# A change to a kernel

A Trainium2 kernel in raw Bass. Each change is traced through the code before it is run; then its result is given, and at the end why.

## The inputs

The reference program's inputs, by name, type and shape:

~~~text
x: float32 [128, 32, 128]
cond_1024: float32 [128, 128]
L0_cond_Wx: float32 [128, 128]
L0_cond_Wh: float32 [128, 128]
L0_cond_b: float32 [128]
L0_ffn_w_gate: float32 [384, 128]
L0_ffn_w_up: float32 [384, 128]
L0_ffn_w_down: float32 [128, 384]
~~~

## The kernel

This version passes the check below.

~~~python
import math
from contextlib import ExitStack
import numpy as np
import concourse.bass as bass
from concourse import mybir
F32 = mybir.dt.float32
F32R = mybir.dt.float32r
ALU = mybir.AluOpType
ACT = mybir.ActivationFunctionType
AX = mybir.AxisListType
P = 128
EXACT = 11
GRID = 2.0 ** -19
GRID_BIAS = 1.5 * 2.0 ** 23 * GRID
COND_SCALE = 8.0
Q4 = 4
RING = 8
TANH_CLAMP = 7.99881172180175781
TANH_SMALL = 0.0004
TANH_NUM = [-2.76076847742355e-16, 2.00018790482477e-13, -8.60467152213735e-11,
            5.12229709037114e-08, 1.48572235717979e-05, 6.37261928875436e-04,
            4.89352455891786e-03]
TANH_DEN = [1.19825839466702e-06, 1.18534705686654e-04, 2.26843463243900e-03,
            4.89352518554385e-03]
ROUND_BIAS = 1.5 * 2.0 ** 23
SETUP_ZEROED = 8
SETUP_DONE = SETUP_ZEROED + 4 + 2 * 7 + 2 * 7 + 2
HALF = P // 2
def top_bits(v):
    m, e = math.frexp(v)
    return math.ldexp(round(m * 4096), e - 12)
NUM0 = float(np.float32(TANH_NUM[0]))
NUM0_PARTS = (top_bits(NUM0), NUM0 - top_bits(NUM0))
TAIL_PAIRS = 10 + 5 + 2 * 11 + 12 + 2 * 14 + 18
def exact_steps(nc, x_sb, hsT, ident, x, cond, Wx, Wh, b):
    with ExitStack() as ctx:
        def sb(name, shape, dt=F32):
            return ctx.enter_context(nc.sbuf_tensor(name, shape, dt))
        def psum(name, shape):
            return ctx.enter_context(nc.psum_tensor(name, shape, F32))
        def sem(name):
            return ctx.enter_context(nc.semaphore(name))
        products = [psum(f"products{i}", [P, 2, Q4, P]) for i in range(2)]
        split_T = psum("split_T", [P, 2, 4, P])
        state_T = psum("state_T", [P, 512])
        moving = [sb(f"moving{c}", [P, 4, 32, P], F32R) for c in range(2)]
        st_all = [sb(f"st_all{c}", [P, 4, P], F32R) for c in range(2)]
        st_hh = [sb(f"st_hh{c}", [P, 4, P], F32R) for c in range(2)]
        st_ll = [sb(f"st_ll{c}", [P, 4, P], F32R) for c in range(2)]
        st_hl = [sb(f"st_hl{c}", [P, 4, P], F32R) for c in range(2)]
        bias_in = sb("bias_in", [P, P], F32R)
        bias_out = sb("bias_out", [P, P], F32R)
        ones = sb("ones", [P, 1, P], F32R)
        x_now = sb("x_now", [P, 4, 2, 64], F32R)
        h_split = sb("h_split", [P, 4, 2, 64], F32R)
        p1 = [sb(f"p1_{i}", [P, 2, Q4, P]) for i in range(2)]
        H = sb("H", [P, RING, 2, P])
        H_moved = sb("H_moved", [P, 2, P])
        A = sb("A", [P, 2, P])
        low = sb("low", [P, 2, P])
        r = sb("r", [P, 2, P])
        shift = [sb(f"shift{i}", [P, 2, P]) for i in range(2)]
        h_now = sb("h_now", [P, P])
        b_rows = sb("b_rows", [P, P])
        hscale = sb("hscale", [P, 2])
        spare = [EXACT + 1]
        def in_spare(shape):
            slots = math.prod(shape[1:]) // P
            v = hsT[:, spare[0]:spare[0] + slots, :].rearrange("p a n -> p (a n)")
            spare[0] += slots
            assert spare[0] <= hsT.shape[1]
            if len(shape) == 4:
                return v.rearrange("p (a b n) -> p a b n", a=shape[1], b=shape[2])
            return v.rearrange("p (a b c d n) -> p a b c d n", a=shape[1], b=shape[2], c=shape[3], d=shape[4])
        sq, small, poly, prod, rsum, back = (in_spare([P, 2, 2, HALF]) for _ in range(6))
        cross = in_spare([P, 2, 2, 2, 2, HALF])
        sq_split, poly_split = (H[:, k:k + 2, :, :].bitcast(F32R).rearrange("p a s (l n) -> p a s l n", l=2)
                                for k in (1, 3))
        err = H[:, 5, :, :].rearrange("p a (l n) -> p a l n", l=2)
        z, zc = H[:, 6, 0, :], H[:, 6, 1, :]
        coef = sb("coef", [P, 7, 2])
        w_piece = [H[:, 2 * c:2 * c + 2, :, :].bitcast(F32R).rearrange("p a b h -> p (a b) h") for c in range(2)]
        mask = sb("mask", [P, 32])
        x_in, cond_in, w_in, b_in = sem("x_in"), sem("cond_in"), sem("w_in"), sem("b_in")
        mask_ready = sem("mask_ready")
        setup_done = sem("setup_done")
        act_setup = sem("act_setup")
        split_ready = sem("split_ready")
        x_high = sem("x_high")
        x_low = sem("x_low")
        transposed = sem("transposed")
        stationary_ready = sem("stationary_ready")
        state_stored = sem("state_stored")
        p1_ready = sem("p1_ready")
        p1_copied = sem("p1_copied")
        p2_ready = sem("p2_ready")
        grid_sum = sem("grid_sum")
        moved = sem("moved")
        low_done = sem("low_done")
        rounded = sem("rounded")
        carried = sem("carried")
        shift_made = sem("shift_made")
        shifted = sem("shifted")
        tanh_op = sem("tanh_op")
        LINKS = P
        BLOCKS = LINKS // RING
        QUADS = LINKS // Q4
        CREDIT = RING
        SHIFTS = BLOCKS + 3
        block = ctx.enter_context(nc.Block())
        @block.sync
        def _(sp):
            sp.dma_start(x_sb[:, :, :], x).then_inc(x_in, 16)
            sp.dma_start(h_now[:, :], cond).then_inc(cond_in, 16)
            for c, W in enumerate((Wx, Wh)):
                for q in range(4):
                    sp.dma_start(p1[c][32 * q:32 * q + 32, 0, :, :],
                                 W.rearrange("(g j) h -> j g h", j=32)).then_inc(w_in, 16)
            sp.dma_start(b_rows[:, :], b.partition_broadcast(P)).then_inc(b_in, 16)
        @block.gpsimd
        def _(pool):
            nc.gpsimd.memset(mask[:, :], 0.0).then_inc(mask_ready, 1)
            nc.gpsimd.memset(ident[:, :], 0.0).then_inc(mask_ready, 1)
            pool.wait_ge(mask_ready, 2)
            for q in range(4):
                nc.gpsimd.affine_select(out=mask[32 * q:32 * q + 32, :], in_=mask[32 * q:32 * q + 32, :],
                                        compare_op=ALU.not_equal, fill=1.0, base=0, pattern=[[-1, 32]],
                                        channel_multiplier=1).then_inc(mask_ready, 1)
                pool.wait_ge(mask_ready, q + 3)
            nc.gpsimd.affine_select(out=ident[:, :], in_=ident[:, :], compare_op=ALU.not_equal, fill=1.0,
                                    base=0, pattern=[[-1, P]], channel_multiplier=1).then_inc(mask_ready, 1)
            pool.wait_ge(x_in, 16)
            pool.wait_ge(setup_done, SETUP_DONE)
            with pool.Fori(0, EXACT) as t:
                pool.wait_ge(x_high, t + 1)
                nc.gpsimd.tensor_tensor(x_now[:, :, :, 32:64], x_sb[:, bass.ds(t, 1), :]
                                        .rearrange("p t (g j) -> p g t j", j=32).broadcast_to([P, 4, 2, 32]),
                                        x_now[:, :, :, 0:32].bitcast(F32), ALU.subtract).then_inc(x_low, 1)
                pool.wait_ge(carried, 2 * CREDIT + t * (2 * LINKS))
                pool.wait_ge(shift_made, t * SHIFTS + 3)
                nc.gpsimd.tensor_tensor(H[:, RING - 1, :, :], shift[0][:, :, :], shift[0][:, :, :],
                                        ALU.add).then_inc(moved, 1)
                with pool.Fori(0, BLOCKS // 2) as i:
                    for half in range(2):
                        pool.wait_ge(shift_made, t * SHIFTS + i * 2 + (half + 3))
                        pool.wait_ge(moved, t * (BLOCKS + 1) + i * 2 + (half + 1))
                        pool.wait_ge(grid_sum, CREDIT + t * LINKS + i * (2 * RING) + half * RING)
                        nc.gpsimd.tensor_tensor(H_moved[:, :, :], H[:, RING - 1, :, :], shift[1 - half][:, :, :],
                                                ALU.add).then_inc(moved, 1)
                        for m in range(RING):
                            k = i * (2 * RING) + (half * RING + m)
                            if m % Q4 == 0:
                                pool.wait_ge(p1_copied, t * QUADS + i * 4 + (2 * half + m // Q4 + 1))
                            pool.wait_ge(carried, t * (2 * LINKS) + k * 2 + 2)
                            if m == 0:
                                pool.wait_ge(moved, t * (BLOCKS + 1) + i * 2 + (half + 2))
                            else:
                                pool.wait_ge(grid_sum, CREDIT + t * LINKS + k)
                            nc.gpsimd.tensor_tensor(
                                H[:, m, :, :], H_moved[:, :, :] if m == 0 else H[:, m - 1, :, :],
                                p1[m // Q4][:, :, m % Q4, :], ALU.add).then_inc(grid_sum, 1)
        @block.scalar
        def _(act):
            act.wait_ge(x_in, 16)
            act.wait_ge(setup_done, SETUP_DONE)
            with act.Fori(0, EXACT) as t:
                nc.scalar.copy(x_now[:, :, :, 0:32], x_sb[:, bass.ds(t, 1), :]
                               .rearrange("p t (g j) -> p g t j", j=32).broadcast_to([P, 4, 2, 32])).then_inc(x_high, 1)
                act.wait_ge(transposed, t + 1)
                for c in range(2):
                    nc.scalar.copy(st_all[c][:, :, :], split_T[:, c, :, :])
                    nc.scalar.mul(st_hh[c][0:32, :, :], split_T[0:32, c, :, :], -1.0)
                    nc.scalar.mul(st_ll[c][32:64, :, :], split_T[32:64, c, :, :], -1.0)
                    nc.scalar.mul(st_hl[c][64:128, :, :], split_T[64:128, c, :, :], -1.0) \
                        .then_inc(stationary_ready, 1)
                nc.scalar.copy(hsT[:, bass.ds(t, 1), :], state_T[:, 0:P].rearrange("p (a n) -> p a n", a=1)) \
                    .then_inc(state_stored, 1)
                with act.Fori(0, BLOCKS) as i:
                    for u in range(2):
                        act.wait_ge(p1_ready, t * QUADS + i * 2 + (u + 1))
                        act.wait_ge(grid_sum, t * LINKS + i * RING + (u * Q4 + Q4))
                        nc.scalar.copy(p1[u][:, :, :, :], products[u][:, :, :, :]).then_inc(p1_copied, 1)
            act.wait_ge(transposed, EXACT + 1)
            nc.scalar.copy(hsT[:, EXACT, :], state_T[:, 0:P]).then_inc(state_stored, 1)
        @block.tensor
        def _(pe):
            ones_quad = ones[:, :, :].broadcast_to([P, Q4, P])
            def transpose_state():
                nc.tensor.transpose(state_T[:, 0:P], h_now[:, :], ident[:, :]).then_inc(transposed, 1)
            pe.wait_ge(mask_ready, 7)
            pe.wait_ge(setup_done, SETUP_DONE)
            with pe.Fori(0, EXACT) as t:
                pe.wait_ge(split_ready, t * 2 + 2)
                pe.wait_ge(x_low, t + 1)
                for c, split in ((0, x_now), (1, h_split)):
                    for g in range(4):
                        nc.tensor.transpose(split_T[:, c, g, :],
                                            split[:, g, :, :].bitcast(F32).rearrange("p a b -> p (a b)"),
                                            ident[:, :])
                transpose_state()
                for g in range(4):
                    with pe.Fori(0, 4) as i:
                        pe.wait_ge(stationary_ready, t * 2 + 2)
                        for u in range(2):
                            pe.wait_ge(low_done, t * (2 * LINKS) + i * (2 * RING) + 2 * (g * 32 + u * Q4 + Q4))
                            for c in range(2):
                                out = products[u][:, c, :, :]
                                rhs = moving[c][:, g, bass.ds(i * RING + u * Q4, Q4), :]
                                nc.tensor.matmul(out, bias_in[:, :], ones_quad, start=True, stop=False)
                                nc.tensor.matmul(out, st_all[c][:, g, :], rhs, start=False, stop=False)
                                last = nc.tensor.matmul(out, bias_out[:, :], ones_quad, start=False, stop=True)
                            last.then_inc(p1_ready, 1)
                            pe.wait_ge(p1_copied, t * QUADS + i * 2 + (g * 8 + u + 1))
                            for c in range(2):
                                out = products[u][:, c, :, :]
                                rhs = moving[c][:, g, bass.ds(i * RING + u * Q4, Q4), :]
                                for st in (st_hh, st_hl, st_ll):
                                    last = nc.tensor.matmul(out, st[c][:, g, :], rhs, start=False,
                                                            stop=(st is st_ll), skip_group_check=True)
                            last.then_inc(p2_ready, 1)
            pe.wait_ge(split_ready, 2 * EXACT + 2)
            pe.wait_ge(state_stored, EXACT)
            transpose_state()
        @block.vector
        def _(dve):
            n_setup = [0]
            def setup(ins):
                n_setup[0] += 1
                ins.then_inc(setup_done, 1)
                dve.wait_ge(setup_done, n_setup[0])
            def f(ap):
                return ap.bitcast(F32)
            for c in range(2):
                for st in (st_hh, st_hl, st_ll):
                    setup(nc.vector.memset(f(st[c][:, :, :]), 0.0))
            setup(nc.vector.memset(f(bias_in[:, :]), 0.0))
            setup(nc.vector.memset(f(bias_out[:, :]), 0.0))
            assert n_setup[0] == SETUP_ZEROED
            setup(nc.vector.memset(f(bias_in[0:1, :]), GRID_BIAS))
            setup(nc.vector.memset(f(bias_out[0:1, :]), -GRID_BIAS))
            setup(nc.vector.memset(f(ones[:, :, :]), 1.0))
            setup(nc.vector.memset(hscale[:, :], COND_SCALE))
            for j, (a, bb) in enumerate(zip(TANH_NUM, [1.0, 1.0, 1.0] + TANH_DEN)):
                setup(nc.vector.memset(coef[:, j, 0:1], a))
                setup(nc.vector.memset(coef[:, j, 1:2], bb))
            dve.wait_ge(w_in, 16 * 8)
            dve.wait_ge(mask_ready, 7)
            for c in range(2):
                w = p1[c][:, 0, :, :]
                setup(nc.vector.tensor_copy(w_piece[c][:, :, :], w))
                for q in (1, 2):
                    s = slice(32 * q, 32 * q + 32)
                    setup(nc.vector.tensor_tensor(w_piece[c][s, :, :], w[s, :, :],
                                                  f(w_piece[c][s, :, :]), ALU.subtract))
                for g in range(4):
                    setup(nc.vector.tensor_tensor(
                        moving[c][:, g, :, :],
                        f(w_piece[c][:, g, :]).rearrange("p (a h) -> p a h", a=1).broadcast_to([P, 32, P]),
                        mask[:, :].rearrange("p (k a) -> p k a", a=1).broadcast_to([P, 32, P]), ALU.mult))
            dve.wait_ge(cond_in, 16)
            setup(nc.vector.tensor_scalar(h_now[:, :], h_now[:, :], 1.0 / COND_SCALE, None, ALU.mult))
            n_op = [0]
            now = [None]
            cols = [slice(HALF * c, HALF * c + HALF) for c in range(2)]
            def op(make, behind=0):
                for c in range(2):
                    if n_op[0] > behind:
                        dve.wait_ge(tanh_op, now[0] * (2 * TAIL_PAIRS) + 2 * (n_op[0] - behind) + (c - 1))
                    make(c).then_inc(tanh_op, 1)
                n_op[0] += 1
            def twice(v):
                return v.rearrange("p (a n) -> p a n", a=1).broadcast_to([P, 2, HALF])
            def parts(v, c, lanes, axis):
                w = f(v[:, c, :, 0:lanes, :]).rearrange("p s a n -> p s (a n)")
                w = w.rearrange("p (a s) n -> p a s n", a=1) if axis == 1 else w.rearrange("p s (a n) -> p s a n", a=1)
                return w.broadcast_to([P, 2, 2, lanes * HALF])
            def rest_sums(lanes, two_sum=None):
                total = [cross[:, c, 0, 0, 0:lanes, :] for c in range(2)]
                sum_in = (lambda v: op(lambda c: nc.vector.tensor_tensor(total[c], total[c], v(c), ALU.add),
                                       behind=0 if two_sum is None else 1))
                op(lambda c: nc.vector.tensor_tensor(total[c], total[c], back[:, c, 0:lanes, :], ALU.subtract))
                if two_sum is not None:
                    op(lambda c: nc.vector.tensor_tensor(err[:, c, :, :], rsum[:, c, :, :], back[:, c, :, :],
                                                         ALU.subtract), behind=1)
                sum_in(lambda c: cross[:, c, 0, 1, 0:lanes, :])
                if two_sum is not None:
                    op(lambda c: nc.vector.tensor_tensor(err[:, c, :, :], two_sum, err[:, c, :, :],
                                                         ALU.subtract), behind=1)
                sum_in(lambda c: cross[:, c, 1, 0, 0:lanes, :])
                op(lambda c: nc.vector.tensor_tensor(total[c], total[c], cross[:, c, 1, 1, 0:lanes, :], ALU.add))
                if two_sum is not None:
                    op(lambda c: nc.vector.tensor_tensor(total[c], total[c], err[:, c, :, :], ALU.add))
            hv = h_now[:, :].rearrange("p (g a j) -> p g a j", a=1, j=32).broadcast_to([P, 4, 2, 32])
            h_hi, h_lo = h_split[:, :, :, 0:32], h_split[:, :, :, 32:64]
            setup(nc.vector.tensor_copy(h_hi, hv))
            nc.vector.tensor_tensor(h_lo, hv, f(h_hi), ALU.subtract) \
                .then_inc(split_ready, 2)
            assert n_setup[0] == SETUP_DONE
            nc.vector.memset(A[:, :, :], 0.0).then_inc(carried, 2 * CREDIT)
            nc.vector.memset(low[:, :, :], 0.0).then_inc(low_done, 2 * CREDIT)
            nc.vector.memset(r[:, :, :], 0.0).then_inc(grid_sum, CREDIT)
            dve.wait_ge(b_in, 16)
            with dve.Fori(0, EXACT) as t:
                now[0] = t
                n_op[0] = 0
                dve.wait_ge(carried, 2 * CREDIT + t * (2 * LINKS))
                dve.wait_ge(low_done, 2 * CREDIT + t * (2 * LINKS))
                nc.vector.memset(A[:, :, :], 0.0).then_inc(shift_made, 1)
                nc.vector.memset(shift[0][:, :, :], 0.0).then_inc(shift_made, 1)
                nc.vector.memset(shift[1][:, :, :], 0.0).then_inc(shift_made, 1)
                with dve.Fori(0, BLOCKS // 2) as i:
                    for half in range(2):
                        dve.wait_ge(shift_made, t * SHIFTS + i * 2 + (half + 3))
                        dve.wait_ge(carried, 2 * CREDIT + t * (2 * LINKS) + i * (4 * RING) + half * 2 * RING)
                        nc.vector.tensor_tensor(A[:, :, :], A[:, :, :], shift[1 - half][:, :, :],
                                                ALU.subtract).then_inc(shifted, 1)
                        dve.wait_ge(shifted, t * BLOCKS + i * 2 + (half + 1))
                        for m in range(RING):
                            k = i * (2 * RING) + (half * RING + m)
                            if m % Q4 == 0:
                                dve.wait_ge(p2_ready, t * QUADS + i * 4 + (2 * half + m // Q4 + 1))
                            if m == Q4:
                                dve.wait_ge(carried, 2 * CREDIT + t * (2 * LINKS) + k * 2)
                                nc.vector.tensor_scalar(shift[half][:, :, :], A[:, :, :], GRID_BIAS, -GRID_BIAS,
                                                        ALU.add, ALU.add).then_inc(shift_made, 1)
                            for c in range(2):
                                if m:
                                    dve.wait_ge(carried, 2 * CREDIT + t * (2 * LINKS) + k * 2 + (c - 1))
                                nc.vector.tensor_tensor(low[:, c, :], A[:, c, :], products[m // Q4][:, c, m % Q4, :],
                                                        ALU.subtract).then_inc(low_done, 1)
                            dve.wait_ge(grid_sum, CREDIT + t * LINKS + k + 1)
                            for c in range(2):
                                dve.wait_ge(low_done, 2 * CREDIT + t * (2 * LINKS) + k * 2 + (c + 1))
                                nc.vector.tensor_tensor(r[:, c, :], H[:, m, c, :], low[:, c, :],
                                                        ALU.add).then_inc(rounded, 1)
                            for c in range(2):
                                dve.wait_ge(rounded, t * (2 * LINKS) + k * 2 + (c + 1))
                                nc.vector.tensor_tensor(A[:, c, :], r[:, c, :], H[:, m, c, :],
                                                        ALU.subtract).then_inc(carried, 1)
                dve.wait_ge(shift_made, t * SHIFTS + SHIFTS)
                n_op[0] = 0
                op(lambda c: nc.vector.tensor_tensor(zc[:, cols[c]], r[:, 0, cols[c]], b_rows[:, cols[c]], ALU.add))
                op(lambda c: nc.vector.scalar_tensor_tensor(
                    out=z[:, cols[c]], in0=r[:, 1, cols[c]], scalar=hscale[:, c:c + 1], in1=zc[:, cols[c]],
                    op0=ALU.mult, op1=ALU.add))
                op(lambda c: nc.vector.memset(hscale[:, c:c + 1], 1.0))
                op(lambda c: nc.vector.tensor_scalar(zc[:, cols[c]], z[:, cols[c]], -TANH_CLAMP, TANH_CLAMP,
                                                     ALU.max, ALU.min), behind=1)
                op(lambda c: nc.vector.tensor_tensor(sq[:, c, :, :], twice(zc[:, cols[c]]), twice(zc[:, cols[c]]),
                                                     ALU.mult))
                op(lambda c: nc.vector.tensor_copy(sq_split[:, c, 0, :, :], sq[:, c, :, :]))
                op(lambda c: nc.vector.tensor_scalar(prod[:, c, 0, :], sq[:, c, 0, :], TANH_NUM[0], None, ALU.mult),
                   behind=1)
                op(lambda c: nc.vector.tensor_tensor(sq_split[:, c, 1, :, :], sq[:, c, :, :],
                                                     f(sq_split[:, c, 0, :, :]), ALU.subtract), behind=1)
                op(lambda c: nc.vector.tensor_scalar(back[:, c, 0, :], prod[:, c, 0, :], TANH_NUM[1], -TANH_NUM[1],
                                                     ALU.add, ALU.add), behind=1)
                for u in range(2):
                    op(lambda c, u=u: nc.vector.tensor_scalar(cross[:, c, :, u, 0, :], f(sq_split[:, c, :, 0, :]),
                                                              NUM0_PARTS[u], None, ALU.mult), behind=1)
                rest_sums(1)
                op(lambda c: nc.vector.scalar_tensor_tensor(out=poly[:, c, 0, :], in0=prod[:, c, 0, :],
                                                            scalar=TANH_NUM[1], in1=cross[:, c, 0, 0, 0, :],
                                                            op0=ALU.add, op1=ALU.add))
                for j in range(2, 7):
                    lanes = 1 if j < 4 else 2
                    if j == 4:
                        op(lambda c: nc.vector.memset(poly[:, c, 1, :], TANH_DEN[0]))
                    v = [poly[:, c, 0:lanes, :] for c in range(2)]
                    add = coef[:, j, 0:lanes].rearrange("p (a b) -> p a b", b=1).broadcast_to([P, lanes, HALF])
                    op(lambda c: nc.vector.tensor_copy(poly_split[:, c, 0, 0:lanes, :], v[c]))
                    op(lambda c: nc.vector.tensor_tensor(prod[:, c, 0:lanes, :], sq[:, c, 0:lanes, :], v[c],
                                                         ALU.mult), behind=1)
                    op(lambda c: nc.vector.tensor_tensor(poly_split[:, c, 1, 0:lanes, :], v[c],
                                                         f(poly_split[:, c, 0, 0:lanes, :]), ALU.subtract), behind=1)
                    op(lambda c: nc.vector.tensor_tensor(rsum[:, c, 0:lanes, :], prod[:, c, 0:lanes, :], add,
                                                         ALU.add), behind=1)
                    op(lambda c: nc.vector.tensor_tensor(
                        cross[:, c, :, :, 0:lanes, :].rearrange("p s u a n -> p s u (a n)") if lanes == 2
                        else cross[:, c, :, :, 0, :],
                        parts(sq_split, c, lanes, 2), parts(poly_split, c, lanes, 1), ALU.mult), behind=1)
                    op(lambda c: nc.vector.tensor_tensor(back[:, c, 0:lanes, :], rsum[:, c, 0:lanes, :], add,
                                                         ALU.subtract), behind=1)
                    rest_sums(lanes, two_sum=add if j > 4 else None)
                    op(lambda c: nc.vector.tensor_tensor(v[c], rsum[:, c, 0:lanes, :], cross[:, c, 0, 0, 0:lanes, :],
                                                         ALU.add))
                op(lambda c: nc.vector.reciprocal(prod[:, c, 1, :], poly[:, c, 1, :]))
                op(lambda c: nc.vector.tensor_tensor(prod[:, c, 0, :], zc[:, cols[c]], poly[:, c, 0, :], ALU.mult),
                   behind=1)
                op(lambda c: nc.vector.tensor_tensor(poly[:, c, 0, :], prod[:, c, 0, :], prod[:, c, 1, :], ALU.mult))
                op(lambda c: nc.vector.scalar_tensor_tensor(out=small[:, c, 0, :], in0=z[:, cols[c]], scalar=-1.0,
                                                            in1=z[:, cols[c]], op0=ALU.mult, op1=ALU.max), behind=1)
                op(lambda c: nc.vector.tensor_copy(poly_split[:, c, 0, :, :], poly[:, c, :, :]), behind=1)
                op(lambda c: nc.vector.scalar_tensor_tensor(out=small[:, c, 1, :], in0=small[:, c, 0, :],
                                                            scalar=TANH_SMALL, in1=z[:, cols[c]],
                                                            op0=ALU.is_lt, op1=ALU.mult), behind=1)
                op(lambda c: nc.vector.tensor_tensor(poly_split[:, c, 1, :, :], poly[:, c, :, :],
                                                     f(poly_split[:, c, 0, :, :]), ALU.subtract), behind=1)
                op(lambda c: nc.vector.tensor_tensor(
                    cross[:, c, :, :, 0, :],
                    f(poly_split[:, c, :, 0, :]).rearrange("p s (u n) -> p s u n", u=1)
                    .broadcast_to([P, 2, 2, HALF]),
                    f(poly_split[:, c, :, 1, :]).rearrange("p (s u) n -> p s u n", s=1)
                    .broadcast_to([P, 2, 2, HALF]), ALU.mult))
                for n, (s, u) in enumerate(((0, 0), (0, 1), (1, 0), (1, 1))):
                    op(lambda c, n=n, s=s, u=u: nc.vector.tensor_tensor(
                        back[:, c, 0, :], back[:, c, 0, :] if n else prod[:, c, 0, :], cross[:, c, s, u, 0, :],
                        ALU.subtract))
                op(lambda c: nc.vector.tensor_tensor(back[:, c, 0, :], back[:, c, 0, :], prod[:, c, 1, :], ALU.mult))
                op(lambda c: nc.vector.tensor_tensor(back[:, c, 1, :], poly[:, c, 0, :], back[:, c, 0, :], ALU.add))
                op(lambda c: nc.vector.scalar_tensor_tensor(out=back[:, c, 1, :], in0=small[:, c, 0, :],
                                                            scalar=TANH_SMALL, in1=back[:, c, 1, :],
                                                            op0=ALU.is_ge, op1=ALU.mult))
                op(lambda c: nc.vector.tensor_tensor(h_now[:, cols[c]], back[:, c, 1, :], small[:, c, 1, :], ALU.add))
                op(lambda c: nc.vector.tensor_copy(h_hi[:, 2 * c:2 * c + 2], hv[:, 2 * c:2 * c + 2]))
                assert n_op[0] == TAIL_PAIRS, n_op[0]
                for c in range(2):
                    dve.wait_ge(tanh_op, t * (2 * TAIL_PAIRS) + 2 * TAIL_PAIRS + (c - 1))
                    nc.vector.tensor_tensor(h_lo[:, 2 * c:2 * c + 2], hv[:, 2 * c:2 * c + 2],
                                            f(h_hi[:, 2 * c:2 * c + 2]), ALU.subtract).then_inc(split_ready, 1)
def rest(nc, x_sb, hsT, ident, Wx, Wh, b, w_gate, w_up, w_down, out):
    T = 32
    I = w_gate.shape[0]
    M = I // P
    TOK = T * P
    CH = 512
    NCH = TOK // CH
    QMAX = 32767.0
    with ExitStack() as ctx:
        def sb(name, shape, dt=F32):
            return ctx.enter_context(nc.sbuf_tensor(name, shape, dt))
        def psum(name, shape):
            return ctx.enter_context(nc.psum_tensor(name, shape, F32))
        def sem(name):
            return ctx.enter_context(nc.semaphore(name))
        REST = T - EXACT
        wx = sb("wx", [P, P])
        wh = sb("wh", [P, P])
        b_col = sb("b_col", [P, 1])
        b_use = sb("b_use", [P, 1])
        xT = sb("xT", [P, REST, P])
        w_raw = sb("w_raw", [P, 3, M, P])
        w_amax = sb("w_amax", [P, 3, M * 4])
        w_scale = sb("w_scale", [P, 3, M * 4])
        w_inv = sb("w_inv", [P, 3, M * 4])
        wT = sb("wT", [P, 3, M, P])
        up = sb("up", [P, M, TOK])
        gate = sb("gate", [P, M, TOK])
        sig = [sb(f"sig{i}", [P, TOK]) for i in range(2)]
        amax = sb("amax", [P, 5, 2 * M * NCH])
        peak = sb("peak", [P, 5])
        peak_all = sb("peak_all", [P, 5])
        scale = sb("scale", [P, 5])
        inv = sb("inv", [P, 5])
        z_ps = psum("z_ps", [P, 512])
        t_ps = [psum(f"t_ps{i}", [P, 512]) for i in range(2)]
        y_ps = [psum(f"y_ps{i}", [P, 512]) for i in range(4)]
        w_in = sem("w2_in")
        wd_in = sem("wd_in")
        turned = sem("turned")
        turned_out = sem("turned_out")
        z_ready = sem("z_ready")
        state_ready = sem("state_ready")
        w_ready = sem("w_ready")
        v_op = sem("v_op")
        peak_ready = sem("peak_ready")
        peak_shared = sem("peak_shared")
        h_quantised = sem("h_quantised")
        y_ready = sem("y_ready")
        y_copied = sem("y_copied")
        y_peaked = sem("y_peaked")
        gate_quantised = sem("gate_quantised")
        sig_ready = sem("sig_ready")
        o_quantised = sem("o_quantised")
        down_ready = sem("down_ready")
        summed = sem("summed")
        stored = sem("stored")
        block = ctx.enter_context(nc.Block())
        XG = (REST + 3) // 4
        tokens = hsT[:, 1:T + 1, :].rearrange("p t n -> p (t n)")
        HS, UP, GATE, GS, O = range(5)
        @block.sync
        def _(sp):
            sp.dma_start(wx[:, :], Wx).then_inc(w_in, 16)
            sp.dma_start(wh[:, :], Wh).then_inc(w_in, 16)
            sp.dma_start(b_col[:, :], b.rearrange("(h a) -> h a", a=1)).then_inc(w_in, 16)
            sp.dma_start(w_raw[:, 0, :, :], w_up.rearrange("(m o) i -> o m i", o=P)).then_inc(wd_in, 16)
            sp.dma_start(w_raw[:, 1, :, :], w_gate.rearrange("(m o) i -> o m i", o=P)).then_inc(wd_in, 16)
            sp.dma_start(w_raw[:, 2, :, :], w_down.rearrange("o (m i) -> o m i", i=P)).then_inc(wd_in, 16)
            for c in range(NCH):
                sp.wait_ge(summed, c + 1)
                sp.dma_start(out[:, 4 * c:4 * c + 4, :], x_sb[:, 4 * c:4 * c + 4, :]).then_inc(stored, 16)
            sp.wait_ge(stored, 16 * NCH)
        @block.tensor
        def _(pe):
            for j in range(XG):
                if j >= 2:
                    pe.wait_ge(turned_out, j - 1)
                for u in range(min(4, REST - 4 * j)):
                    last = nc.tensor.transpose(t_ps[j % 2][:, u * P:(u + 1) * P],
                                               x_sb[:, EXACT + 4 * j + u, :], ident[:, :])
                last.then_inc(turned, 1)
            pe.wait_ge(w_in, 48)
            pe.wait_ge(turned_out, XG)
            with pe.Fori(0, REST) as t:
                pe.wait_ge(state_ready, t + 1)
                nc.tensor.matmul(z_ps[:, 0:P], wx[:, :], xT[:, bass.ds(t, 1), :], start=True, stop=False)
                nc.tensor.matmul(z_ps[:, 0:P], wh[:, :], hsT[:, bass.ds(t + EXACT, 1), :],
                                 start=False, stop=True).then_inc(z_ready, 1)
            pe.wait_ge(w_ready, 1)
            for j in range(3):
                if XG + j >= 2:
                    pe.wait_ge(turned_out, XG + j - 1)
                for m in range(M):
                    last = nc.tensor.transpose(t_ps[(XG + j) % 2][:, m * P:(m + 1) * P],
                                               w_raw[:, j, m, :], ident[:, :])
                last.then_inc(turned, 1)
            pe.wait_ge(turned_out, XG + 3)
            n = 0
            for c in range(NCH):
                pe.wait_ge(h_quantised, c + 1)
                for j in range(2):
                    for m in range(M):
                        if n >= 4:
                            pe.wait_ge(y_copied, n - 3)
                        nc.tensor.matmul(y_ps[n % 4][:, :], wT[:, j, m, :], tokens[:, c * CH:(c + 1) * CH],
                                         start=True, stop=True).then_inc(y_ready, 1)
                        n += 1
            for c in range(NCH):
                pe.wait_ge(o_quantised, c + 1)
                if c >= 4:
                    pe.wait_ge(summed, c - 3)
                for u in range(4):
                    for m in range(M):
                        last = nc.tensor.matmul(y_ps[c % 4][:, u * P:(u + 1) * P],
                                                up[:, m, c * CH + u * P:c * CH + (u + 1) * P],
                                                wT[:, 2, m, :], start=(m == 0), stop=(m == M - 1))
                last.then_inc(down_ready, 1)
        @block.scalar
        def _(act):
            act.wait_ge(w_in, 48)
            nc.scalar.copy(b_use[:, :], b_col[:, :]).then_inc(state_ready, 1)
            act.wait_ge(state_ready, 1)
            with act.Fori(0, REST) as t:
                act.wait_ge(z_ready, t + 1)
                nc.scalar.activation(hsT[:, bass.ds(t + (EXACT + 1), 1), :],
                                     z_ps[:, 0:P].rearrange("p (a n) -> p a n", a=1), ACT.Tanh,
                                     bias=b_use[:, 0:1]).then_inc(state_ready, 1)
            n = 0
            for c in range(NCH):
                for dst in (up, gate):
                    for m in range(M):
                        act.wait_ge(y_ready, n + 1)
                        nc.scalar.copy(dst[:, m, c * CH:(c + 1) * CH], y_ps[n % 4][:, :]).then_inc(y_copied, 1)
                        n += 1
            for m in range(M):
                act.wait_ge(gate_quantised, m + 1)
                if m >= 2:
                    act.wait_ge(peak_ready, 3 + m - 1)
                nc.scalar.activation(sig[m % 2][:, :], gate[:, m, :], ACT.Sigmoid).then_inc(sig_ready, 1)
        @block.gpsimd
        def _(pool):
            for i, n in ((HS, 1), (UP, 2), (GATE, 2), (GS, 2 + M + 1), (O, 2 + M + 2)):
                pool.wait_ge(peak_ready, n)
                nc.gpsimd.partition_all_reduce(peak_all[:, i:i + 1], peak[:, i:i + 1], P,
                                               bass.bass_isa.ReduceOp.absmax).then_inc(peak_shared, 1)
        @block.vector
        def _(dve):
            n_op = [0]
            def op(ins):
                n_op[0] += 1
                ins.then_inc(v_op, 1)
                dve.wait_ge(v_op, n_op[0])
            for j in range(XG):
                dve.wait_ge(turned, j + 1)
                w = min(4, REST - 4 * j)
                nc.vector.tensor_copy(xT[:, 4 * j:4 * j + w, :].rearrange("p t n -> p (t n)"),
                                      t_ps[j % 2][:, 0:w * P]).then_inc(turned_out, 1)
            dve.wait_ge(wd_in, 48)
            wb = w_raw[:, :, :, :].rearrange("p j m (b i) -> p (j m b) i", i=32)
            sc = [v[:, :, :].rearrange("p j b -> p (j b)") for v in (w_amax, w_scale, w_inv)]
            per_w = [v.rearrange("p (b a) -> p b a", a=1).broadcast_to([P, 3 * M * 4, 32]) for v in sc]
            op(nc.vector.tensor_reduce(sc[0], wb, AX.X, ALU.max, apply_absolute_value=True))
            op(nc.vector.tensor_scalar(sc[1], sc[0], 1.0 / 7.0, 1e-12, ALU.mult, ALU.max))
            op(nc.vector.reciprocal(sc[2], sc[1]))
            op(nc.vector.tensor_tensor(wb, wb, per_w[2], ALU.mult))
            op(nc.vector.tensor_scalar(wb, wb, ROUND_BIAS, -ROUND_BIAS, ALU.add, ALU.add))
            op(nc.vector.tensor_scalar(wb, wb, -8.0, 7.0, ALU.max, ALU.min))
            nc.vector.tensor_tensor(wb, wb, per_w[1], ALU.mult).then_inc(w_ready, 1)
            for j in range(3):
                dve.wait_ge(turned, XG + j + 1)
                nc.vector.tensor_copy(wT[:, j, :, :].rearrange("p m o -> p (m o)"),
                                      t_ps[(XG + j) % 2][:, 0:M * P]).then_inc(turned_out, 1)
            def scales(i, n):
                dve.wait_ge(peak_shared, n)
                op(nc.vector.tensor_scalar(scale[:, i:i + 1], peak_all[:, i:i + 1], 1.0 / QMAX, 1e-12,
                                           ALU.mult, ALU.max))
                op(nc.vector.reciprocal(inv[:, i:i + 1], scale[:, i:i + 1]))
            def quantise(v, i, done=None, by=1):
                op(nc.vector.tensor_scalar(v, v, inv[:, i:i + 1], ROUND_BIAS, ALU.mult, ALU.add))
                last = nc.vector.tensor_scalar(v, v, ROUND_BIAS, scale[:, i:i + 1], ALU.subtract, ALU.mult)
                if done is None:
                    op(last)
                else:
                    last.then_inc(done, by)
            dve.wait_ge(state_ready, REST + 1)
            nc.vector.tensor_reduce(peak[:, HS:HS + 1], tokens, AX.X, ALU.max,
                                    apply_absolute_value=True).then_inc(peak_ready, 1)
            scales(HS, 1)
            for c in range(NCH):
                quantise(tokens[:, c * CH:(c + 1) * CH], HS, h_quantised)
            for n in range(2 * M * NCH):
                c, j, m = n // (2 * M), n // M % 2, n % M
                dve.wait_ge(y_copied, n + 1)
                at = c * M + m
                y = (up, gate)[j][:, m, c * CH:(c + 1) * CH]
                nc.vector.tensor_reduce(amax[:, UP + j, at:at + 1], y, AX.X, ALU.max,
                                        apply_absolute_value=True).then_inc(y_peaked, 1)
            dve.wait_ge(y_peaked, 2 * M * NCH)
            op(nc.vector.tensor_reduce(peak[:, UP:UP + 1], amax[:, UP, 0:M * NCH], AX.X, ALU.max))
            nc.vector.tensor_reduce(peak[:, GATE:GATE + 1], amax[:, GATE, 0:M * NCH], AX.X,
                                    ALU.max).then_inc(peak_ready, 1)
            scales(UP, 2)
            scales(GATE, 3)
            dve.wait_ge(y_copied, 2 * M * NCH)
            for m in range(M):
                quantise(gate[:, m, :], GATE, gate_quantised)
            for m in range(M):
                quantise(up[:, m, :], UP)
                s, g = sig[m % 2][:, :], gate[:, m, :]
                dve.wait_ge(sig_ready, m + 1)
                op(nc.vector.tensor_scalar(s, s, 65536.0, ROUND_BIAS, ALU.mult, ALU.add))
                op(nc.vector.tensor_scalar(s, s, ROUND_BIAS, 65535.0, ALU.subtract, ALU.min))
                op(nc.vector.scalar_tensor_tensor(out=g, in0=s, scalar=1.0 / 65536.0, in1=g,
                                                  op0=ALU.mult, op1=ALU.mult))
                nc.vector.tensor_reduce(amax[:, GS, m:m + 1], g, AX.X, ALU.max,
                                        apply_absolute_value=True).then_inc(peak_ready, 1)
            dve.wait_ge(peak_ready, 2 + M)
            nc.vector.tensor_reduce(peak[:, GS:GS + 1], amax[:, GS, 0:M], AX.X, ALU.max).then_inc(peak_ready, 1)
            scales(GS, 4)
            for m in range(M):
                quantise(gate[:, m, :], GS)
                op(nc.vector.tensor_tensor(up[:, m, :], gate[:, m, :], up[:, m, :], ALU.mult))
                op(nc.vector.tensor_reduce(amax[:, O, m:m + 1], up[:, m, :], AX.X, ALU.max,
                                           apply_absolute_value=True))
            nc.vector.tensor_reduce(peak[:, O:O + 1], amax[:, O, 0:M], AX.X, ALU.max).then_inc(peak_ready, 1)
            scales(O, 5)
            for c in range(NCH):
                quantise(up[:, :, c * CH:(c + 1) * CH], O, o_quantised)
            for c in range(NCH):
                dve.wait_ge(down_ready, c + 1)
                xv = x_sb[:, 4 * c:4 * c + 4, :].rearrange("p t d -> p (t d)")
                nc.vector.tensor_tensor(xv, xv, y_ps[c % 4][:, :], ALU.add).then_inc(summed, 1)
def build(nc, x, cond, Wx, Wh, b, w_gate, w_up, w_down, out):
    with ExitStack() as ctx:
        x_sb = ctx.enter_context(nc.sbuf_tensor("x_sb", [P, 32, P], F32))
        hsT = ctx.enter_context(nc.sbuf_tensor("hsT", [P, 33, P], F32))
        ident = ctx.enter_context(nc.sbuf_tensor("ident", [P, P], F32))
        exact_steps(nc, x_sb, hsT, ident, x, cond, Wx, Wh, b)
        rest(nc, x_sb, hsT, ident, Wx, Wh, b, w_gate, w_up, w_down, out)
def kernel(x, cond_1024, L0_cond_Wx, L0_cond_Wh, L0_cond_b, L0_ffn_w_gate, L0_ffn_w_up, L0_ffn_w_down):
    import numpy as np
    import concourse.bacc as bacc
    from concourse.bass_utils import run_bass_kernel_spmd
    nc = bacc.Bacc("TRN2", target_bir_lowering=False, num_devices=1)
    given = dict(x=x, cond=cond_1024, Wx=L0_cond_Wx, Wh=L0_cond_Wh, b=L0_cond_b, w_gate=L0_ffn_w_gate,
                 w_up=L0_ffn_w_up, w_down=L0_ffn_w_down)
    arrays = {f"in_{k}": np.ascontiguousarray(v) for k, v in given.items()}
    ins = [nc.dram_tensor(k, v.shape, F32, kind="ExternalInput").ap() for k, v in arrays.items()]
    out = nc.dram_tensor("out", arrays["in_x"].shape, F32, kind="ExternalOutput").ap()
    build(nc, *ins, out)
    return run_bass_kernel_spmd(nc, [arrays], core_ids=[0]).results[0]["out"]
~~~

## The check

Each version is built for the chip and then run in the instruction-level simulator with its race detector on. The run must end, and the outputs must be finite and agree with the reference within bounds. A version can fail by a data race, a semaphore race, a deadlock, NaN or inf, wrong values, a read of memory that it has not written, or a refusal by the build. The simulator fills memory that was never written with NaN and refuses most reads of bytes that still belong to an earlier tile.

## Change 1, to the kernel above

~~~diff
--- before.py
+++ after.py
@@ -100,13 +100,12 @@
         rounded = sem("rounded")
         carried = sem("carried")
         shift_made = sem("shift_made")
-        shifted = sem("shifted")
         tanh_op = sem("tanh_op")
         LINKS = P
         BLOCKS = LINKS // RING
         QUADS = LINKS // Q4
         CREDIT = RING
-        SHIFTS = BLOCKS + 3
+        SHIFTS = BLOCKS + 1
         block = ctx.enter_context(nc.Block())
         @block.sync
         def _(sp):
@@ -137,28 +136,26 @@
                                         .rearrange("p t (g j) -> p g t j", j=32).broadcast_to([P, 4, 2, 32]),
                                         x_now[:, :, :, 0:32].bitcast(F32), ALU.subtract).then_inc(x_low, 1)
                 pool.wait_ge(carried, 2 * CREDIT + t * (2 * LINKS))
-                pool.wait_ge(shift_made, t * SHIFTS + 3)
-                nc.gpsimd.tensor_tensor(H[:, RING - 1, :, :], shift[0][:, :, :], shift[0][:, :, :],
-                                        ALU.add).then_inc(moved, 1)
+                pool.wait_ge(shift_made, t * SHIFTS + 1)
+                nc.gpsimd.tensor_tensor(H_moved[:, :, :], A[:, :, :], A[:, :, :], ALU.add).then_inc(moved, 1)
                 with pool.Fori(0, BLOCKS // 2) as i:
                     for half in range(2):
-                        pool.wait_ge(shift_made, t * SHIFTS + i * 2 + (half + 3))
-                        pool.wait_ge(moved, t * (BLOCKS + 1) + i * 2 + (half + 1))
-                        pool.wait_ge(grid_sum, CREDIT + t * LINKS + i * (2 * RING) + half * RING)
-                        nc.gpsimd.tensor_tensor(H_moved[:, :, :], H[:, RING - 1, :, :], shift[1 - half][:, :, :],
-                                                ALU.add).then_inc(moved, 1)
                         for m in range(RING):
                             k = i * (2 * RING) + (half * RING + m)
                             if m % Q4 == 0:
                                 pool.wait_ge(p1_copied, t * QUADS + i * 4 + (2 * half + m // Q4 + 1))
                             pool.wait_ge(carried, t * (2 * LINKS) + k * 2 + 2)
                             if m == 0:
-                                pool.wait_ge(moved, t * (BLOCKS + 1) + i * 2 + (half + 2))
+                                pool.wait_ge(moved, t * (BLOCKS + 1) + i * 2 + (half + 1))
                             else:
                                 pool.wait_ge(grid_sum, CREDIT + t * LINKS + k)
                             nc.gpsimd.tensor_tensor(
                                 H[:, m, :, :], H_moved[:, :, :] if m == 0 else H[:, m - 1, :, :],
                                 p1[m // Q4][:, :, m % Q4, :], ALU.add).then_inc(grid_sum, 1)
+                        pool.wait_ge(shift_made, t * SHIFTS + i * 2 + (half + 2))
+                        pool.wait_ge(grid_sum, CREDIT + t * LINKS + i * (2 * RING) + (half + 1) * RING)
+                        nc.gpsimd.tensor_tensor(H_moved[:, :, :], H[:, RING - 1, :, :], shift[half][:, :, :],
+                                                ALU.add).then_inc(moved, 1)
         @block.scalar
         def _(act):
             act.wait_ge(x_in, 16)
@@ -306,36 +303,30 @@
                 dve.wait_ge(carried, 2 * CREDIT + t * (2 * LINKS))
                 dve.wait_ge(low_done, 2 * CREDIT + t * (2 * LINKS))
                 nc.vector.memset(A[:, :, :], 0.0).then_inc(shift_made, 1)
-                nc.vector.memset(shift[0][:, :, :], 0.0).then_inc(shift_made, 1)
-                nc.vector.memset(shift[1][:, :, :], 0.0).then_inc(shift_made, 1)
                 with dve.Fori(0, BLOCKS // 2) as i:
                     for half in range(2):
-                        dve.wait_ge(shift_made, t * SHIFTS + i * 2 + (half + 3))
-                        dve.wait_ge(carried, 2 * CREDIT + t * (2 * LINKS) + i * (4 * RING) + half * 2 * RING)
-                        nc.vector.tensor_tensor(A[:, :, :], A[:, :, :], shift[1 - half][:, :, :],
-                                                ALU.subtract).then_inc(shifted, 1)
-                        dve.wait_ge(shifted, t * BLOCKS + i * 2 + (half + 1))
                         for m in range(RING):
                             k = i * (2 * RING) + (half * RING + m)
                             if m % Q4 == 0:
                                 dve.wait_ge(p2_ready, t * QUADS + i * 4 + (2 * half + m // Q4 + 1))
+                            for c in range(2):
+                                dve.wait_ge(carried, 2 * CREDIT + t * (2 * LINKS) + k * 2 + (c - 1))
+                                nc.vector.tensor_tensor(low[:, c, :], A[:, c, :], products[m // Q4][:, c, m % Q4, :],
+                                                        ALU.subtract).then_inc(low_done, 1)
                             if m == Q4:
-                                dve.wait_ge(carried, 2 * CREDIT + t * (2 * LINKS) + k * 2)
                                 nc.vector.tensor_scalar(shift[half][:, :, :], A[:, :, :], GRID_BIAS, -GRID_BIAS,
                                                         ALU.add, ALU.add).then_inc(shift_made, 1)
-                            for c in range(2):
-                                if m:
-                                    dve.wait_ge(carried, 2 * CREDIT + t * (2 * LINKS) + k * 2 + (c - 1))
-                                nc.vector.tensor_tensor(low[:, c, :], A[:, c, :], products[m // Q4][:, c, m % Q4, :],
-                                                        ALU.subtract).then_inc(low_done, 1)
                             dve.wait_ge(grid_sum, CREDIT + t * LINKS + k + 1)
                             for c in range(2):
                                 dve.wait_ge(low_done, 2 * CREDIT + t * (2 * LINKS) + k * 2 + (c + 1))
                                 nc.vector.tensor_tensor(r[:, c, :], H[:, m, c, :], low[:, c, :],
                                                         ALU.add).then_inc(rounded, 1)
+                            if m == RING - 1:
+                                dve.wait_ge(moved, t * (BLOCKS + 1) + i * 2 + (half + 2))
                             for c in range(2):
                                 dve.wait_ge(rounded, t * (2 * LINKS) + k * 2 + (c + 1))
-                                nc.vector.tensor_tensor(A[:, c, :], r[:, c, :], H[:, m, c, :],
+                                nc.vector.tensor_tensor(A[:, c, :], r[:, c, :],
+                                                        H_moved[:, c, :] if m == RING - 1 else H[:, m, c, :],
                                                         ALU.subtract).then_inc(carried, 1)
                 dve.wait_ge(shift_made, t * SHIFTS + SHIFTS)
                 n_op[0] = 0
~~~

### Trace

1. The hunks in order.
 - Semaphores: `shifted` disappears, and `SHIFTS` goes from BLOCKS + 3 = 19 to BLOCKS + 1 = 17.
 - GpSimd opening: the write of `H[:, RING - 1]` from `shift[0]` becomes a write of `H_moved` from `A + A`, behind `shift_made` t·17+1.
 - GpSimd loop: the `H_moved` add moves from the head of a block to its tail, reading `shift[half]`. The `moved` wait at m == 0 falls by one.
 - VectorE opening: the memsets of `shift[0]` and `shift[1]` go. So does the block head, with its waits on `shift_made`, `carried` and `shifted` and the in-place subtract on `A`.
 - VectorE link: the `low` pair now precedes the `shift` op, and `if m:` goes. At m == 7 a `moved` wait is added, and `A` is formed from `H_moved`.

2. Counts of `shift_made`. Per step there is one memset of `A` plus one `shift` op per block, 1 + 16 = 17. That agrees with `SHIFTS` and with the closing `dve.wait_ge(shift_made, t * SHIFTS + SHIFTS)`. GpSimd at the tail of block b waits for t·17 + b + 2: block 0 needs 2 (memset and first shift), block 7 needs 9, block 15 needs 17. Each value is reached by exactly the shift it reads.

3. Counts of `moved`. Per step there is one opening add plus 16 tails, 17 = BLOCKS + 1. Block b's first link waits for t·17 + b + 1: block 0 waits for the opening add, block 15 for the tail of block 14. VectorE at m == 7 waits for t·17 + b + 2, the tail of its own block; at b = 15 that is 17. Consistent.

4. Can the new `moved` wait deadlock? In block 0, VectorE makes `shift[0]` at m = 4, before it stops at m = 7. The GpSimd tail needs `shift_made` ≥ 2 and `grid_sum` ≥ 16. Link 7's sum waits for `carried` ≥ 16, the credit alone. So the tail runs and `moved` reaches 2. Block 15 has the same shape: link 127 on GpSimd needs `carried` t·256 + 256, which is links up to 119, all in block 14 or earlier. PE and ScalarE wait only on `low_done`, `grid_sum`, `p1_ready` and `p1_copied`, whose meanings did not move. No cycle appears.

5. Overwrites of `H_moved`. The tail of block b writes it after `grid_sum` reaches 8 + t·128 + 8(b+1), so GpSimd's own read at m == 0 has completed. VectorE's read in block b−1 is at link 8b−1. GpSimd's link 8b+7 waited for `carried` t·256 + 16b + 16, which is the credit of 16 plus 16b, so links 0 to 8b−1 are carried. Between steps, the opening add waits for `carried` 16 + t·256, and VectorE's last increment came after its own wait on the last `moved`. All of these are ordered.

6. Overwrites of `shift[half]`. VectorE rewrites `shift[0]` in block b+2, after waiting at link 7 of block b on the `moved` of the GpSimd tail that read it. Its read of `A` at m == 4 follows `carried` 16 + t·256 + 2k from the c = 1 `low` op, so both halves of link k−1 are complete. The later write of `A` waits on `rounded` from `r` ops issued after the shift op on the same in-order engine.

7. Scratch slots. The tail of a step uses `H` slots 1 to 6. GpSimd writes slot 0 of the next step only after `p1_copied`, which descends from `split_ready`, whose producer follows the whole `tanh_op` chain. Slot 7 is outside the tail. No new overlap here.

8. GpSimd's new read of `A` in `A[:, :, :], A[:, :, :]` waits for `shift_made` t·17+1, the memset itself. VectorE's first rewrite of `A` waits for `rounded`, which follows `grid_sum` link 0, which follows `moved` 1. Both sides are ordered. All operands lie in SBUF, so GpSimd may read them.

9. What orders VectorE's own first read of `A`? The writer is `nc.vector.memset(A[:, :, :], 0.0).then_inc(shift_made, 1)`. The reader at k = 0 is `nc.vector.tensor_tensor(low[:, c, :], A[:, c, :], products...`. Between them stand `p2_ready` ≥ t·32 + 1 and `carried` ≥ 16 + t·256 + (c − 1), that is 15 and 16 at t = 0. The second was already satisfied at the head of the step by `dve.wait_ge(carried, 2 * CREDIT + t * (2 * LINKS))`, before the memset was issued. It says nothing of the memset.

10. Does `p2_ready` carry the memset indirectly? At t = 0 its chain is PE matmuls behind `stationary_ready`, `low_done` ≥ 8 (credit 16) and `p1_copied` ≥ 1. The ScalarE copy waits for `p1_ready` ≥ 1 and `grid_sum` ≥ 4 (credit 8). None needs a GpSimd sum of this step, so the GpSimd wait on `shift_made` is not in the chain. `stationary_ready` descends from `split_ready` and `x_low`, both independent of this memset. At t = 5 the `grid_sum` wait is 644 against 648 already present, and the result is the same.

11. The removed block supplied the edge: `dve.wait_ge(shift_made, ... + 3)`, then the subtract, then `dve.wait_ge(shifted, ...)`. The only `shift_made` wait left on VectorE is at the end of the step. Does queue order suffice? The Trainium skill's page "VectorE: DVE Perf Modes" states that the drain between VectorE ops does not make a same-engine read-after-write safe and that a semaphore removes the stale read. No other VectorE op sits between the two whose completion is awaited. The memset and the first `low` read of the same bytes are therefore unordered, in every step.

12. Would the values suffer? In real time the matmul chain probably outlasts the memset, so zeros are likely read; `r - H_moved` equals the former `(r - H) - shift` in exact terms, since `H_moved = H + shift` on the grid. Wrong values are thus less likely than a race report.

13. Weighing. Counts, credits, `H_moved` and `shift` reuse all close. The one open place is the memset of `A` followed by the `low` read at k = 0, with the waits that covered it removed and neither of the remaining ones depending on the memset. It occurs at t = 0 on every schedule, before any numerical consequence. The forecast is a data race on `A` within the VectorE queue; the remaining doubt is whether the long indirect delay through `p2_ready` is credited as ordering.

Verdict before the run: it fails with a data race (chance of passing: 12 in 100).

### Result

The version failed with a data race.

~~~text
RaceCondition: Single-core race (core 0)
READ(A) without proper synchronization with prior op WRITE(A) which is DVE instruction #47, but this READ is only synchronized with DVE instructions through #46.
Prior Instruction I-887 : DVE Memset wait:S[low_done]>=R[DVE_tmp_883] out=[dt.float32@A_set:[[256, 128], [1, 256]]] mode=Const constant=0  update:S[shift_made]++1
Current Instruction I-911 : DVE TensorTensor wait:S[carried]>=R[DVE_tmp_908] out=[dt.float32@low_set:[[256, 128], [1, 128]]] in=[dt.float32@A_set:[[256, 128], [1, 128]], dt.float32@products0_set:[[1024, 128], [1, 128]]] op=AluOpType.subtract  update:S[low_done]++1
~~~

## Trying a fix

Step 11 found it: DVE instruction #47, the per-step memset of `A` (I-887), increments `shift_made`, but the first `low` read (I-911) waits on `carried` and is synchronized only through #46. The repair must make VectorE wait for `shift_made` t·17+1 before the link loop.

~~~diff
--- before.py
+++ after.py
@@ -304,4 +304,5 @@
                 dve.wait_ge(low_done, 2 * CREDIT + t * (2 * LINKS))
                 nc.vector.memset(A[:, :, :], 0.0).then_inc(shift_made, 1)
+                dve.wait_ge(shift_made, t * SHIFTS + 1)
                 with dve.Fori(0, BLOCKS // 2) as i:
                     for half in range(2):
~~~

The new wait names the count that the memset alone produces: 17 increments per earlier step, then one. It covers both halves of `A` for the first `low` pair, and it depends on no other engine, so it adds no cycle. The counts of `shift_made` and `moved` stay as they were. What remains is a fault hidden later, in the reuse of `H_moved` or `shift`, or in the rounding of `r - H_moved`; both appear sound. Chance of passing: 90 in 100.

The patched version passed the check.

The run confirms that the added wait clears the race and that no other fault shows in the check; the patched version was not run on a chip. It cures the fault and gives up no part of the change: the wait asks only for the memset, which the link loop's first `A` read needs. "The repair must make VectorE wait" "before the link loop" is too strong: the same wait just before the first `low` read, at m == 0, would also do.

## Why change 1 failed

The message and the Trainium skill's "VectorE: DVE Perf Modes" show the rule: on VectorE a same-engine read after write needs a wait or an explicit drain, since the automatic drain between ops does not make it safe. In the passing kernel, the block head's wait on `shift_made`, the subtract on `A` and the wait on `shifted` made the edge.

On a chip the matmul chain probably outlasts the memset, so stale data is unlikely though nothing orders it; not run.

The trace in hindsight. The forecast was right. Steps 9 to 11 decided it, and they hold. Step 4 says that PE and ScalarE wait only on four semaphores; the code also has them wait on `split_ready`, `x_low` and `stationary_ready` (PE) and `transposed` (ScalarE), among others, which close no cycle. The doubt in step 13, whether the delay through `p2_ready` counts as ordering, is settled for the checker: it does not. Step 12's view that zeros would probably be read was not tested on a chip. The trace named no second fault, and the patched version showed none in the check.

To carry over. When a block of waits is removed between an engine's write and its own next read of those bytes, check that a remaining wait depends on that write, and that it was not already satisfied before the write issued.
